# A change to a kernel

A Trainium2 kernel in raw Bass. Each change is traced through the code before it is run; then its result is given, and at the end why.

## The inputs

From the reference program:

~~~python
kernel_name = 'mk_lm_tower_d1_tok_ids1024_r4_ae537c'
~~~

The reference program's inputs, by name, type and shape:

~~~text
x: int32 [2, 2048]
L0_tok_emb_table: float32 [64, 179]
L0_tok_proj_w: float32 [77, 2112]
L0_tok_proj_b: float32 [77]
L0_tok_window: float32 [64]
L0_attn_Wq: float32 [256, 256]
L0_attn_bq: float32 [256]
L0_attn_Wk: float32 [256, 256]
L0_attn_bk: float32 [256]
L0_attn_Wv: float32 [256, 256]
L0_attn_bv: float32 [256]
L0_ffn_router_w: float32 [256, 8]
L0_ffn_router_b: float32 [8]
L0_ffn_w1: float32 [8, 256, 512]
L0_ffn_b1: float32 [8, 512]
L0_ffn_w2: float32 [8, 512, 256]
L0_ffn_b2: float32 [8, 256]
~~~

## The kernel

This version passes the check below. Parts that the changes do not touch are left out, as marked.

~~~python
from contextlib import ExitStack
import numpy as np
import concourse.bass as bass
from concourse import mybir
ALU = mybir.AluOpType
ACT = mybir.ActivationFunctionType
AX = mybir.AxisListType
F32 = mybir.dt.float32
F16 = mybir.dt.float16
BF16 = mybir.dt.bfloat16
I32 = mybir.dt.int32
P = 128
B, L = 2, 2048
TOK = B * L
V, NF, FR = 64, 33, 33
H, DE = 256, 179
DS = H - DE
NFP = 17
KZ = V + FR + 1
GRP, NG = 512, TOK // 512
NT = TOK // P
TPG = GRP // P
WCTX = 2
WIN = GRP + 2 * WCTX
KEYS = P + 2 * WCTX
EVEN = KZ - 2
HW = WIN // 2
OW = H + 8 + 1
E, FF = 8, 512
CAP = 1280
ST = CAP // P
UNIT = 2 * P
UPE = CAP // UNIT
NU = E * UPE
POS = (2 * TOK + E * (UNIT - 1)) // UNIT
BOTH = ((2 * TOK + E * (P - 1)) // P) // 2
SMALL = POS - BOTH
EARLY = 7
EARLY_CHUNKS = 2
RY = 8
AHEAD = 7
BATCH = 4
FT = FF // P
STAGES = 10
EXTRA = 384
KEX = 2 * WCTX
XB = 8
GB = 4
RING = 16
ROW = H + 16
META = E + 1
FAR = 32768.0
CHUNKS = ((0, 2), (2, 2), (4, 2), (6, 2))
EPS = 1e-5
SEGS = 4
SEG = WIN // SEGS
SEG_ROWS = NG // 2 * SEGS
LOW_ON_DVE = (0, 1, 2, 11, 12, 13, 14, 15)
BY_PRODUCT = 2
TINY = 1e-30
FLOOR = -88.0
SEED, SEED_A, SEED_B = 0x5F1FFFF9, 0.703952253, 2.38924456
R_GAIN = 0.375 * SEED_A
DFT_SCALE = 256.0
X_SCALE = 16.0
W_SCALE = 256.0
FRAMES_PER_BANK = 512 // (2 * NFP)
C_DFT = 0
C_IOTA = C_DFT + 4 * NFP
C_PART = C_IOTA + P
C_ID = C_PART + 1
C_TRI = C_ID + P
C_SUM = C_TRI + P
C_ROW97 = C_SUM + 2 * SEG_ROWS - 1
C_TOK = C_ROW97 + KZ
C_PREF = C_TOK + NT
C_BASE = C_PREF + E
C_LIM = C_BASE + E
C_DUMP = C_LIM + E
C_PAD = C_DUMP + 2 * NT
C_BLOCK = C_PAD + ST
C_FULL = C_BLOCK + TPG
C_MORE = C_FULL + NU
C_SOME = C_MORE + NU
C_ROW = C_SOME + NU
C_EXPERT = C_ROW + 1
C_INSIDE = C_EXPERT + 1
NCONST = C_INSIDE + 1
def wait(eng, sem, value):
    if isinstance(value, int) and value <= 0:
        return
    eng.wait_ge(sem, value)
def build(nc, ids_frames, ids_win, window, emb, proj_w, proj_b, wq, wk, wv, bqk, bv, wr, br,
          w1, b1, w2, b2, consts, frames_of, masks, out):
    with ExitStack() as ctx:
        def sb(name, shape, dt=F32):
            return ctx.enter_context(nc.sbuf_tensor(name, shape, dt))
        def sem(name):
            return ctx.enter_context(nc.semaphore(name))
# ... lines 100 to 105 left out
        before = sb("before", [P, E])
# ... lines 107 to 124 left out
        def carve(region, at, parts, dims, dt=F32, first=0):
            size = {F32: 4, I32: 4, F16: 2, BF16: 2}[dt]
            n = int(np.prod(dims))
            words = (n * size + 3) // 4
            ap = region[first:first + parts, at:at + words]
            if dt != F32:
                ap = ap.bitcast(dt)
            if len(dims) > 1:
                names = [f"d{i}" for i in range(len(dims))]
                ap = ap.rearrange(f"p ({' '.join(names)}) -> p {' '.join(names)}",
                                  **{m: d for m, d in zip(names[1:], dims[1:])})
            return ap
# ... lines 137 to 159 left out
        stage += stage[:2 * E - STAGES]
        mask = carve(reg_a, 0, P, [4, TPG, KEYS])
        used = 4 * TPG * KEYS
        def work(parts, dims, dt=F32):
            nonlocal used
            ap = carve(reg_a, used, parts, dims, dt)
            used += (int(np.prod(dims)) * (2 if dt in (F16, BF16) else 4) + 3) // 4
            return ap
        u = work(KZ, [2, WIN])
        gT = work(KZ, [GRP])
        sm = work(P, [TPG, KEYS])
        pr = work(P, [TPG, KEYS])
        zm = carve(reg_a, used - TPG * KEYS, KZ, [2, HW])
        prT = work(P, [GRP])
        prE = work(TPG * KEX, [TPG, 32])
        zm_odd = carve(reg_a, used, KZ, [2, HW])
        ut = work(P, [TPG, KZ])
        utE = work(TPG * KEX, [KZ])
        yT = work(KZ, [GRP])
        inv_std = work(KZ, [2, WIN])
        sd = work(SEG_ROWS, [SEG])
        rinv = work(SEG_ROWS, [SEG])
        nmx = work(P, [TPG])
        psum_row = work(P, [TPG])
        prec = work(P, [TPG])
        warm = work(P, [2])
        uE = work(KZ, [2, TPG * KEX])
        prX = work(P, [TPG * KEX])
        assert used <= 8960
        qT = carve(reg_a, 4 * TPG * KEYS + 2 * WIN, P, [2, B, KZ])
        kT = carve(reg_a, 4 * TPG * KEYS + 2 * WIN + GRP + 2 * TPG * KEYS, P, [2, B, KZ])
        projT = carve(reg_a, 4 * TPG * KEYS + 2 * WIN + 2 * B * KZ, DS, [B * FR])
        cut = 0
        def route(dims, dt=F32):
            nonlocal cut
            ap = carve(reg_r, cut, P, dims, dt)
            cut += int(np.prod(dims))
            return ap
        lg, ex, c1, p2, c2, far, cell = (route([8, E]) for _ in range(7))
        oh = route([2, 8, E])
        both = route([2, 8, E])
        picked, ordered = route([2, 8]), route([2, 8])
        vm, k1, m2_, k2, half = (route([8]) for _ in range(5))
        newly = route([E])
        assert cut <= 896
        stats = sb("stats", [P, NT, 6])
        gap, var2, half_v, seed = (sb(n, [P, NT]) for n in ("gap", "var2", "half_v", "seed"))
        wq_s = carve(reg_p, 0, P, [2, H])
        wk_s = carve(reg_p, 512, P, [2, H])
        wv_s = carve(reg_p, 1024, P, [2, H])
        wr_s = sb("wr_s", [P, 2, E])
        ta = sb("ta", [KZ, B, OW])
        tb = sb("tb", [KZ, B, OW])
        tcT = sb("tcT", [P, 2, B, KZ])
        tvT = sb("tvT", [P, 2, B, KZ])
        ball = sb("ball", [KZ, B, KZ])
        mall = sb("mall", [KZ, B, KZ])
        tmean = sb("tmean", [KZ, 4, B])
        bqk_s = sb("bqk_s", [P, 2, 2])
        br_s = sb("br_s", [P, E])
        win_s = sb("win_s", [P, 1])
        ids_f = carve(reg_h, 7722, P, [B * FR], I32)
        wd = carve(reg_h, 7788, P, [2, 2 * NFP])
        wd_hi = carve(reg_h, 7856, P, [2, 2 * NFP], F16)
        wd16 = carve(reg_h, 7890, P, [2, 2 * NFP], F16)
        bv_s = carve(reg_h, 8192, 1, [H])
        pb_col = carve(reg_h, 8448, DS, [1])
        epsr = sb("epsr", [P, 1])
        tiny = sb("tiny", [P, 1])
        r16 = sb("r16", [P, NT])
        hout = carve(reg_p, 0, P, [2, TPG, H])
        b2s = carve(reg_w, 0, P, [E, H])
        bank = [ctx.enter_context(nc.psum_tensor(f"bank{i}", [P, 512], F32)) for i in range(8)]
        bank_s = [bank[0], bank[1]]
        at_ = 2 * KEYS + 8 * E
        ranks = bank[1][:, 2 * KEYS:at_]
        totals = bank[1][0:NU, at_:at_ + E]
        flags = bank[1][0:NU, at_ + E:at_ + E + NU]
        listed = bank[1][0:1, at_ + E + NU:at_ + E + 4 * NU]
        assert at_ + E + 4 * NU <= 512
        slot_rows = nc.dram_tensor("slot_rows", [E * CAP + 2 * TOK, ROW], F32, kind="Internal").ap()
        slot_x = slot_rows.bitcast(F16)
        inv_dram = nc.dram_tensor("inv_rows", [NG, WIN], F32, kind="Internal").ap()
        ld_con_first = sem("ld_con_first")
        ld_con, ld_ids, ld_emb, ld_pw = sem("ld_con"), sem("ld_ids"), sem("ld_emb"), sem("ld_pw")
        ld_proj, ld_zc, ld_mask = sem("ld_proj"), sem("ld_zc"), sem("ld_mask")
        ld_win, ld_bias = sem("ld_win"), sem("ld_bias")
        ld_stage = [sem(f"ld_stage{k}") for k in range(STAGES)]
        ld_b2 = sem("ld_b2")
        wd_chain, wd_ready, oh_ready = sem("wd_chain"), sem("wd_ready"), sem("oh_ready")
        dft_done, sq_done, m2_done, root_done, mag_done = (sem(n) for n in (
            "dft_done", "sq_done", "m2_done", "root_done", "mag_done"))
        enc_biased, enc_turned = sem("enc_biased"), sem("enc_turned")
        enc_done, t_zero, t_chain, ta_centred = sem("enc_done"), sem("t_zero"), sem("t_chain"), sem("ta_centred")
        tcT_done, tcT_ready = sem("tcT_done"), sem("tcT_ready")
        m_done, m_ready, q_done, k_done, qk_copied, qk_ready = (sem(n) for n in (
            "m_done", "m_ready", "q_done", "k_done", "qk_copied", "qk_ready"))
        v_done, v_chain, tb_centred, b_done, b_ready = (sem(n) for n in (
            "v_done", "v_chain", "tb_centred", "b_done", "b_ready"))
        tvT_done, tvT_ready, lr_done, tabs_ready = (sem(n) for n in (
            "tvT_done", "tvT_ready", "lr_done", "tabs_ready"))
        z_ready, mz_done, zm_ready, zm_used, sd_ready, rinv_ready, inv_landed, one_landed = (sem(n) for n in (
            "z_ready", "mz_done", "zm_ready", "zm_used", "sd_ready", "rinv_ready", "inv_landed", "one_landed"))
        u_ready, g_done, g_ready, s_done, masked = (sem(n) for n in (
            "u_ready", "g_done", "g_ready", "s_done", "masked"))
        spread_done, u_half = sem("spread_done"), sem("u_half")
        exp_done, rec_ready, probs_ready, ut_done, ut_ready, pt_done = (sem(n) for n in (
            "exp_done", "rec_ready", "probs_ready", "ut_done", "ut_ready", "pt_done"))
        prT_ready, mix_done, mix_ready, o_done, hc_ready = (sem(n) for n in (
            "prT_ready", "mix_done", "mix_ready", "o_done", "hc_ready"))
        stats_ready, prE_ready, uE_ready = sem("stats_ready"), sem("prE_ready"), sem("uE_ready")
        hout_ready, scaled, pair_hi, stage_free, stage_free_v = (sem(n) for n in (
            "hout_ready", "scaled", "pair_hi", "stage_free", "stage_free_v"))
        var_chain, r_ready, x_hi, x_lo, rows_sent, fill_ready, filled = (sem(n) for n in (
            "var_chain", "r_ready", "x_hi", "x_lo", "rows_sent", "fill_ready", "filled"))
        rt_chain, second_ready, half_ready, counts_ready, ranks_done, ranks_read, slots_ready = (sem(n) for n in (
            "rt_chain", "second_ready", "half_ready", "counts_ready", "ranks_done", "ranks_read", "slots_ready"))
        l1_done, gelu_done, hi_ready, lo_ready = (sem(n) for n in (
            "l1_done", "gelu_done", "hi_ready", "lo_ready"))
        y_done, y_scaled, y_ready, b2_ready, misc_ready = (sem(n) for n in (
            "y_done", "y_scaled", "y_ready", "b2_ready", "misc_ready"))
        sent_low = [sem(f"sent_low{c}") for c in range(len(CHUNKS))]
        sent_high = [sem(f"sent_high{c}") for c in range(len(CHUNKS))]
        landed = [sem(f"landed{j}") for j in range(XB)]
        meta_landed = [sem(f"meta_landed{j}") for j in range(XB)]
        scattered, run_open = sem("scattered"), sem("run_open")
        ahead_ready, ahead_counted = sem("ahead_ready"), sem("ahead_counted")
        before_ready, totals_done, totals_read, order_ready, listed_done, table_ready = (sem(n) for n in (
            "before_ready", "totals_done", "totals_read", "order_ready", "listed_done", "table_ready"))
        hout_sent = [sem(f"hout_sent{j}") for j in range(2)]
        iota_f = con[:, C_IOTA:C_IOTA + P]
        part_f = con[:, C_PART:C_PART + 1]
        ident = con[:, C_ID:C_ID + P]
        def chunk_tiles(c):
            first, n = CHUNKS[c]
            return range(TPG * first, TPG * (first + n))
        def ended(g):
            return [c for c, (first, n) in enumerate(CHUNKS) if first + n - 1 == g]
        def chunk_of(n):
            return next(c for c in range(len(CHUNKS)) if n in chunk_tiles(c))
        def tiles_of(p):
            return 1 if EARLY <= p < EARLY + SMALL else 2
        def rows_of(p):
            return P * tiles_of(p)
        def tile_number(p, s):
            return 2 * p + s - min(max(p - EARLY, 0), SMALL)
        def tiles_after(p, j):
            s = {1: 0, FT - 1: 1}.get(j, 2)
            tiles = [(p - 1, s)] if p and s < tiles_of(p - 1) else []
            return tiles + [(p, 0), (p, 1)] if (p, j) == (POS - 1, FT - 1) else tiles
        units = con[0:NU, C_IOTA:C_IOTA + NU]
        def unit_values(engine, column, first):
            turn, last = (0, EARLY) if first < EARLY else (1, min(first + BATCH, POS))
            values = nc.values_load_multi_w_load_instructions(
                table[0:1, turn, column, first:last], engines=[engine],
                min_val=0, max_val=(UNIT * (NU - 1), E - 1)[column],
                skip_runtime_bounds_check_because="the table holds places of a sort of NU units and constants")[1]
            return {first + n: value for n, value in enumerate(values)}
        def new_values(p):
            return p == 0 or (p >= EARLY and (p - EARLY) % BATCH == 0)
        w1_v = w1.rearrange("e (k p) f -> p e k f", p=P)
        w2_v = w2.rearrange("e (k p) f -> p e k f", p=P)
        def load_stage(eng, n):
            src, k = ((w1_v, 2), (w2_v, FT))[n % 2]
            eng.dma_start(stage[n].rearrange("p (k c) -> p k c", k=k), src[:, n // 2, :, :]
                          ).then_inc(ld_stage[n % STAGES], 16)
        def pool_lows(n):
            return n - sum(m < n for m in LOW_ON_DVE)
        def wait_stage(eng, n):
            if n in LOW_ON_DVE:
                eng.wait_ge(stage_free_v, LOW_ON_DVE.index(n) + 1)
            else:
                eng.wait_ge(stage_free, pool_lows(n) + 1)
        def wait_weights(eng):
            eng.wait_ge(stage_free, pool_lows(2 * E))
            eng.wait_ge(stage_free_v, len(LOW_ON_DVE))
# ... lines 336 to 339 left out
        def _(sp):
            sp.dma_start(con[:, 0:C_PART], consts[:, 0:C_PART]).then_inc(ld_con_first, 16)
            sp.dma_start(win_s[:, :], window).then_inc(ld_con_first, 16)
            sp.dma_start(ids_f, ids_frames).then_inc(ld_ids, 16)
            for n in range(2):
# ... lines 345 to 349 left out
            sp.dma_start(pb_col, proj_b.rearrange("(p o) -> p o", o=1)).then_inc(ld_pw, 16)
            sp.wait_ge(t_zero, 1)
            for b in range(B):
                sp.dma_start(ta[0:V, b, 0:DE], emb).then_inc(ld_emb, 16)
# ... lines 354 to 371 left out
            for n in range(STAGES, 2 * E):
                wait_stage(sp, n - STAGES)
                load_stage(sp, n)
            def send_inverse(half):
                sp.wait_ge(rinv_ready, half + 1)
                sp.dma_start(inv_dram[half * (NG // 2):(half + 1) * (NG // 2), :].rearrange(
                    "g (s w) -> (g s) w", s=SEGS), rinv).then_inc(rows_sent, 16)
                sp.wait_ge(rows_sent, 16 * (half + 1))
            def spread_inverse(g):
                if g >= BY_PRODUCT + 2:
                    sp.wait_ge(u_ready, g - 1)
                wait(sp, inv_landed, 32 * (g - BY_PRODUCT))
                src = inv_dram[g:g + 1, :]
                sp.dma_start(inv_std[0:EVEN, g % 2, :], src.partition_broadcast(EVEN)).then_inc(inv_landed, 16)
                sp.dma_start(inv_std[EVEN:KZ - 1, g % 2, :], src).then_inc(inv_landed, 16)
            def send_residual(g):
                sp.wait_ge(hout_ready, (g + 1) * TPG)
                sp.dma_start(out[g * TPG:(g + 1) * TPG, :, :].rearrange("t p c -> p t c"),
                             hout[:, g % 2, :, :]).then_inc(hout_sent[g % 2], 16)
            def load_unit(p, ahead):
                if p < XB:
                    sp.wait_ge(o_done, TPG * (p + 1))
                wait(sp, l1_done, FT * (p - ahead + 1))
                b = p % XB
                wait(sp, meta_landed[b], 16 * (p // XB))
                sp.dma_start(meta[:, p, :, :],
                             slot_rows.bitcast(I32)[bass.ds(rows[p], UNIT), H:H + META].rearrange(
                                 "(s p) c -> p s c", p=P)).then_inc(meta_landed[b], 16)
                sp.dma_start_transpose(out=xT[b], in_=slot_x[bass.ds(rows[p], UNIT), 0:2 * H]
                                       ).then_inc(landed[b], 16)
            rows = {}
            def fill(first):
                sp.wait_ge(fill_ready, 2)
                for e in range(first, first + 2):
                    sp.dma_start(slot_rows[e * CAP:(e + 1) * CAP, :].rearrange("(p t) c -> p t c", p=P),
                                 x2w[:, 0:ST, :]).then_inc(filled, 16)
            send_inverse(0)
            spread_inverse(2)
            spread_inverse(3)
            fill(0)
            fill(2)
            send_inverse(1)
            fill(4)
            spread_inverse(4)
            fill(6)
            sp.dma_start(out[NT:NT + ST, :, :].rearrange("t p c -> (t p) c").rearrange(
                "(p t) c -> p t c", p=P), x2w[:, 0:ST, 0:H]).then_inc(filled, 16)
            spread_inverse(5)
            for g in range(NG):
                if g == 2:
                    wait_weights(sp)
                    sp.dma_start(b2s, b2.partition_broadcast(P)).then_inc(ld_b2, 16)
                if g == NG - 2:
                    for c in range(EARLY_CHUNKS):
                        sp.wait_ge(sent_low[c], 16 * len(chunk_tiles(c)))
                        sp.wait_ge(sent_high[c], 16 * len(chunk_tiles(c)))
                    sp.wait_ge(table_ready, 1)
                    rows.update(unit_values(mybir.EngineType.SP, 0, 0))
                    for p in range(3):
                        load_unit(p, 3)
                if g == NG - 1:
                    load_unit(3, 3)
                send_residual(g)
                if g + 6 < NG:
                    spread_inverse(g + 6)
            for p in range(4, EARLY):
                load_unit(p, 3)
            sp.wait_ge(table_ready, 2)
            for p in range(EARLY, POS):
                if new_values(p):
                    rows.update(unit_values(mybir.EngineType.SP, 0, p))
                if p == EARLY:
                    for c in range(EARLY_CHUNKS, len(CHUNKS)):
                        sp.wait_ge(sent_low[c], 16 * len(chunk_tiles(c)))
                        sp.wait_ge(sent_high[c], 16 * len(chunk_tiles(c)))
                load_unit(p, AHEAD)
            sp.wait_ge(scattered, 16 + 16 * tile_number(POS, 0))
        @block.gpsimd
        def _(pool):
            nc.gpsimd.dma_start(br_s[:, :], br.partition_broadcast(P)).then_inc(scattered, 16)
            nc.gpsimd.memset(ta[:, :, :], 0.0).then_inc(t_zero, 1)
            nc.gpsimd.memset(tb[:, :, :], 0.0).then_inc(t_zero, 1)
            nc.gpsimd.memset(sixteen[:, :], X_SCALE).then_inc(t_zero, 1)
            nc.gpsimd.memset(tiny[:, :], TINY / DFT_SCALE ** 2).then_inc(t_zero, 1)
            nc.gpsimd.memset(x2w, 0.0).then_inc(fill_ready, 1)
            def pair_low(n):
                dst = (w1s, w2s)[n % 2]
                pool.wait_ge(pair_hi, n + 1)
                nc.gpsimd.tensor_tensor(dst[:, 1, n // 2, :, :].rearrange("p k c -> p (k c)"), stage[n],
                                        dst[:, 0, n // 2, :, :].rearrange("p k c -> p (k c)"),
                                        ALU.subtract).then_inc(stage_free, 1)
            for n in range(2 * E):
                if n not in LOW_ON_DVE:
                    pair_low(n)
            pool.wait_ge(filled, 16 * (E + 1))
            def send_rows(c, side):
                pool.wait_ge(slots_ready, c + 1)
                for n in chunk_tiles(c):
                    pool.wait_ge(x_lo, n + 1)
                    nc.gpsimd.indirect_dma_start(
                        out=slot_rows,
                        out_offset=bass.IndirectOffsetOnAxis(ap=slots[:, side, n:n + 1], axis=0),
                        in_=x2w[:, n % RING, :], in_offset=None).then_inc((sent_low, sent_high)[side][c], 16)
            for c in range(len(CHUNKS)):
                send_rows(c, 0)
                send_rows(c, 1)
            for j in range(2):
                pool.wait_ge(hout_sent[j], 8 * NG)
            for p in range(POS):
                if p in (0, EARLY):
                    pool.wait_ge(table_ready, 1 if p < EARLY else 2)
                due_seen = pool.value_load(table[0:1, 0 if p < EARLY else 1, 2, p:p + 1], min_val=16,
                                           max_val=16 + 32 * POS)
                pool.wait_ge(scattered, due_seen)
                pool.sem_inc(run_open, 1)
                pool.wait_ge(meta_landed[p % XB], 16 * (p // XB + 1))
                for s in range(tiles_of(p)):
                    pool.wait_ge(y_ready, tile_number(p, s) + 1)
                    nc.gpsimd.indirect_dma_start(
                        out=out.rearrange("t p c -> (t p) c"),
                        out_offset=bass.IndirectOffsetOnAxis(ap=meta[:, p, s, 0:1], axis=0),
                        in_=y[:, p % RY, s, :], in_offset=None, compute_op=ALU.add).then_inc(scattered, 16)
        @block.scalar
        def _(act):
            act.wait_ge(t_zero, 4)
            nc.scalar.activation(warm[:, 0:1], sixteen[:, 0:1], ACT.Sqrt)
            def pair_high(n):
                act.wait_ge(ld_stage[n % STAGES], 16 * (n // STAGES + 1))
                if n >= 2 * E // 2 - 1:
                    act.wait_ge(z_ready, 2)
                if n in LOW_ON_DVE:
                    nc.scalar.activation((w1s, w2s)[n % 2][:, 0, n // 2, :, :].rearrange("p k c -> p (k c)"), stage[n],
                                         ACT.Copy, scale=W_SCALE).then_inc(pair_hi, 1)
                    return
                nc.scalar.activation(stage[n], stage[n], ACT.Copy, scale=W_SCALE).then_inc(scaled, 1)
                act.wait_ge(scaled, pool_lows(n) + 1)
                nc.scalar.activation((w1s, w2s)[n % 2][:, 0, n // 2, :, :].rearrange("p k c -> p (k c)"), stage[n],
                                     ACT.Copy).then_inc(pair_hi, 1)
            for c, (first, n) in enumerate(chunks):
                act.wait_ge(dft_done, c + 1)
                nc.scalar.activation(sq[:, first:first + n, :, :].rearrange("p f r j -> p (f r j)"),
                                     dft_bank[c][:, 0:n * 2 * NFP], ACT.Square).then_inc(sq_done, 1)
            for c, (first, n) in enumerate(chunks):
                act.wait_ge(m2_done, c + 1)
                nc.scalar.activation(root[:, first:first + n, :], m2[:, first:first + n, :], ACT.Sqrt,
                                     scale=1.0 / DFT_SCALE ** 2, bias=tiny[:, 0:1]).then_inc(root_done, 1)
            for n in range(2):
                pair_high(n)
            act.wait_ge(enc_done, 1)
            act.wait_ge(ld_pw, 32)
            nc.scalar.activation(projT, bank[1][0:DS, 0:B * FR], ACT.Identity, bias=pb_col).then_inc(enc_biased, 1)
            for n in range(2, 6):
                pair_high(n)
            def deviations(half):
                act.wait_ge(zm_used, NG // 2 * (half + 1))
                act.wait_ge(misc_ready, 5)
                wait(act, rinv_ready, half)
                nc.scalar.activation(sd, bank[2 + half][0:SEG_ROWS, 0:SEG], ACT.Sqrt, scale=1.0 / H,
                                     bias=epsr[0:SEG_ROWS, 0:1]).then_inc(sd_ready, 1)
            deviations(0)
            act.wait_ge(q_done, 1)
            nc.scalar.activation(qT[:, :, :, :].rearrange("p j b k -> p (j b k)"), bank[6][:, 0:2 * B * KZ],
                                 ACT.Copy).then_inc(qk_copied, 1)
            act.wait_ge(k_done, 1)
            nc.scalar.activation(kT[:, :, :, :].rearrange("p j b k -> p (j b k)"), bank[7][:, 0:2 * B * KZ],
                                 ACT.Copy).then_inc(qk_copied, 1)
            pair_high(6)
            act.wait_ge(b_done, 1)
            nc.scalar.activation(ball[:, :, :].rearrange("p b k -> p (b k)"), bank[4][0:KZ, 0:B * KZ],
                                 ACT.Copy, scale=-H ** -0.5).then_inc(b_ready, 1)
            pair_high(7)
            def copy_g(g):
                act.wait_ge(g_done, g + 1)
                wait(act, s_done, g)
                nc.scalar.activation(gT, bank[4][0:KZ, :], ACT.Copy).then_inc(g_ready, 1)
            def copy_ut(g):
                act.wait_ge(ut_done, g + 1)
                wait(act, mix_done, g)
                nc.scalar.activation(ut.rearrange("p t k -> p (t k)"), bank[5][:, 0:TPG * KZ],
                                     ACT.Copy).then_inc(ut_ready, 1)
                nc.scalar.activation(utE, bank[5][0:TPG * KEX, TPG * KZ:(TPG + 1) * KZ],
                                     ACT.Copy).then_inc(ut_ready, 1)
            def exps(g, t):
                if t == 0:
                    wait(act, pt_done, g)
                act.wait_ge(masked, TPG * g + t + 1)
                nc.scalar.activation(pr[:, t, :], sm[:, t, :], ACT.Exp, bias=nmx[:, t:t + 1], scale=-1.0,
                                     accum_out=psum_row[:, t:t + 1]).then_inc(exp_done, 1)
            def copy_prT(g):
                act.wait_ge(pt_done, g + 1)
                wait(act, mix_done, g)
                nc.scalar.activation(prT, bank[3][:, :], ACT.Copy).then_inc(prT_ready, 1)
            def rows_high(c, tiles):
                act.wait_ge(r_ready, c + 1)
                act.wait_ge(filled, 16 * (E + 1))
                for n in tiles:
                    if n >= RING:
                        old = chunk_of(n - RING)
                        act.wait_ge(sent_low[old], 16 * len(chunk_tiles(old)))
                        act.wait_ge(sent_high[old], 16 * len(chunk_tiles(old)))
                    nc.scalar.activation(x2[:, n % RING, 0:H], hc[:, n, 0:H], ACT.Copy,
                                         scale=r16[:, n:n + 1]).then_inc(x_hi, 1)
            def residual_rows(g, tiles=range(TPG)):
                wait(act, hout_sent[g % 2], 16 * (g // 2))
                for t in tiles:
                    n = TPG * g + t
                    act.wait_ge(hc_ready, n + 1)
                    nc.scalar.activation(hout[:, g % 2, t, :], hc[:, n, 0:H], ACT.Identity,
                                         bias=hc[:, n, OW - 1:OW]).then_inc(hout_ready, 1)
            def route_halves(c):
                n = len(chunk_tiles(c))
                act.wait_ge(second_ready, c + 1)
                nc.scalar.activation(half[:, 0:n], m2_[:, 0:n], ACT.Tanh, scale=-0.5).then_inc(half_ready, 1)
            def evict(g, t):
                n = TPG * g + t
                act.wait_ge(o_done, n + 1)
                nc.scalar.activation(hc[:, n, :], bank[6 + t % 2][:, 0:OW], ACT.Copy).then_inc(hc_ready, 1)
# ... lines 589 to 618 left out
                    copy_ut(g + 1)
                    for c in ended(g - 1):
                        rows_high(c, chunk_tiles(c)[1:3])
                    for c in ended(g - 2):
                        rows_high(c, chunk_tiles(c)[7:])
                    copy_prT(g + 1)
                if not more:
                    residual_rows(g - 1)
                if more2:
                    copy_g(g + 2)
                if more:
                    for c in ended(g - 1):
                        rows_high(c, chunk_tiles(c)[3:6])
                if g == 3:
                    act.wait_ge(ld_b2, 16)
                    nc.scalar.activation(b2s.rearrange("p e c -> p (e c)"), b2s.rearrange("p e c -> p (e c)"),
                                         ACT.Copy, scale=X_SCALE * W_SCALE).then_inc(b2_ready, 1)
                if g == NG - 2:
                    nc.scalar.activation(warm[:, 0:1], epsr[:, :], ACT.Gelu)
            def stages_of_rows(g):
                act.wait_ge(stage_free, pool_lows(2 * E))
                act.wait_ge(stage_free_v, LOW_ON_DVE.index(13 + g) + 1)
            copy_g(0)
            for n in range(8, 11):
                pair_high(n)
            deviations(1)
            nc.scalar.activation(warm[:, 1:2], epsr[:, :], ACT.Exp)
            for t in range(TPG):
                exps(0, t)
            copy_ut(0)
            pair_high(11)
            copy_prT(0)
            copy_g(1)
            pair_high(12)
            pair_high(13)
            for g in range(NG):
                attend(g)
            last = len(CHUNKS) - 1
            def gelu(p, j):
                n = FT * p + j
                act.wait_ge(l1_done, n + 1)
                wait(act, lo_ready, n - GB + 1)
                nc.scalar.activation(gel[:, n % GB, 0:rows_of(p)], bank[(0, 2, 3)[n % 3]][:, 0:rows_of(p)], ACT.Gelu,
                                     bias=b1s[:, bass.ds(expert[p], 1), j:j + 1].rearrange("p e f -> p (e f)"),
                                     scale=1.0 / (X_SCALE * W_SCALE)).then_inc(gelu_done, 1)
            def weighted(p, s):
                n = tile_number(p, s)
                if s == 0:
                    act.wait_ge(meta_landed[p % XB], 16 * (p // XB + 1))
                    if p >= RY:
                        act.wait_ge(run_open, p - RY + UPE + 1)
                act.wait_ge(y_done, n + 1)
                nc.scalar.activation(y[:, p % RY, s, :], bank[4 + n % 4][:, 0:H], ACT.Copy,
                                     scale=metaf[:, p, s, 1:META][:, bass.ds(expert[p], 1)]).then_inc(y_scaled, 1)
            act.wait_ge(ld_bias, 16)
            expert = {}
            for p in range(POS):
                if new_values(p):
                    act.wait_ge(table_ready, 1 if p < EARLY else 2)
                    expert.update(unit_values(mybir.EngineType.Activation, 1, p))
                for j in range(FT):
                    gelu(p, j)
                    if (p, j) == (0, 1):
                        rows_high(last, chunk_tiles(last)[0:2])
                    if (p, j) == (0, 3):
                        route_halves(last)
                    if (p, j) == (1, 0):
                        rows_high(last, chunk_tiles(last)[2:4])
                    if (p, j) == (1, 1):
                        rows_high(last, chunk_tiles(last)[4:6])
                    if (p, j) == (1, 2):
                        rows_high(last, chunk_tiles(last)[6:])
                    if (p, j) == (1, 3):
                        residual_rows(NG - 1)
                    for tile in tiles_after(p, j):
                        weighted(*tile)
        @block.vector
        def _(dve):
            chain = {}
            def then(ins, s):
                chain[id(s)] = chain.get(id(s), 0) + 1
                ins.then_inc(s, 1)
                dve.wait_ge(s, chain[id(s)])
            dve.wait_ge(ld_con_first, 32)
            wdf = wd.rearrange("p a b -> p (a b)")
            then(nc.vector.tensor_scalar(wdf, con[:, C_DFT:C_DFT + 4 * NFP], win_s[:, 0:1], DFT_SCALE,
                                         ALU.mult, ALU.mult), wd_chain)
            then(nc.vector.tensor_copy(wd_hi.rearrange("p a b -> p (a b)"), wdf), wd_chain)
            nc.vector.tensor_copy(wd16[0:V, :, :], wd_hi[0:V, :, :]).then_inc(wd_ready, 1)
            nc.vector.tensor_tensor(wd16[V:P, :, :], wd[V:P, :, :], wd_hi[V:P, :, :],
                                    ALU.subtract).then_inc(wd_ready, 1)
            dve.wait_ge(ld_ids, 16)
            for first, n in chunks:
                nc.vector.tensor_tensor(
                    onehot[:, first:first + n, :],
                    ids_f[:, first:first + n].unsqueeze(2).to_broadcast([P, n, V]),
                    con[:, C_IOTA:C_IOTA + V].unsqueeze(1).to_broadcast([P, n, V]),
                    ALU.is_equal).then_inc(oh_ready, 1)
            for c, (first, n) in enumerate(chunks):
                dve.wait_ge(sq_done, c + 1)
                nc.vector.tensor_tensor(m2[:, first:first + n, :], sq[:, first:first + n, 0, :],
                                        sq[:, first:first + n, 1, :], ALU.add).then_inc(m2_done, 1)
            for c, (first, n) in enumerate(chunks):
                dve.wait_ge(root_done, c + 1)
                nc.vector.scalar_tensor_tensor(mag[:, first:first + n, :], m2[:, first:first + n, :], 0.0,
                                               root[:, first:first + n, :], ALU.is_gt, ALU.mult).then_inc(mag_done, 1)
            dve.wait_ge(ld_win, 32)
            dve.wait_ge(ld_con, 16)
            for n in range(2):
                nc.vector.tensor_scalar(zall[0:V, n * (NG // 2):(n + 1) * (NG // 2), :].rearrange("p g w -> p (g w)"),
                                        ids[n], part_f[0:V, :], None, ALU.is_equal).then_inc(z_ready, 1)
            nc.vector.memset(epsr[:, :], EPS).then_inc(misc_ready, 1)
            nc.vector.tensor_copy(tri_b[:, :], con[:, C_TRI:C_TRI + P]).then_inc(misc_ready, 1)
            nc.vector.memset(ones_b[:, :], 1.0).then_inc(misc_ready, 1)
            nc.vector.tensor_copy(base_b[:, :], con[:, C_BASE:C_BASE + E]).then_inc(misc_ready, 1)
            nc.vector.memset(before[:, :], 0.0).then_inc(misc_ready, 1)
            dve.wait_ge(fill_ready, 1)
            nc.vector.tensor_copy(x2i[:, 0:ST, H], con[:, C_PAD:C_PAD + ST]).then_inc(fill_ready, 1)
            def pair_low(n):
                dst = (w1s, w2s)[n % 2]
                dve.wait_ge(pair_hi, n + 1)
                nc.vector.scalar_tensor_tensor(dst[:, 1, n // 2, :, :].rearrange("p k c -> p (k c)"), stage[n], W_SCALE,
                                               dst[:, 0, n // 2, :, :].rearrange("p k c -> p (k c)"),
                                               ALU.mult, ALU.subtract).then_inc(stage_free_v, 1)
            for n in range(2):
                pair_low(n)
            dve.wait_ge(ld_emb, 32)
            dve.wait_ge(t_zero, 4)
            dve.wait_ge(enc_turned, 1)
            then(nc.vector.tensor_copy(ta[V:V + FR, :, DE:H],
                                       bank[2][V:V + FR, 0:B * DS].rearrange("p (b d) -> p b d", b=B)), t_chain)
            def centre(tab_ap, src, m, chain_sem, done):
                then(nc.vector.tensor_reduce(tmean[:, m, :], src, AX.X, ALU.add), chain_sem)
                then(nc.vector.tensor_scalar(tmean[:, m + 1, :], tmean[:, m, :], 1.0 / H, None,
                                             ALU.mult), chain_sem)
                nc.vector.tensor_tensor(tab_ap[:, :, 0:H], src,
                                        tmean[:, m + 1, :].unsqueeze(2).to_broadcast([KZ, B, H]),
                                        ALU.subtract).then_inc(done, 1)
                nc.vector.tensor_copy(tab_ap[:, :, OW - 1], tmean[:, m + 1, :]).then_inc(done, 1)
            centre(ta, ta[:, :, 0:H], 0, t_chain, ta_centred)
            dve.wait_ge(tcT_done, 1)
            nc.vector.tensor_copy(tcT[:, :, :, :].rearrange("p k b z -> p (k b z)"),
                                  bank[4][:, 0:2 * B * KZ]).then_inc(tcT_ready, 1)
            dve.wait_ge(m_done, 1)
            nc.vector.tensor_copy(mall[:, :, :].rearrange("p b k -> p (b k)"), bank[5][0:KZ, 0:B * KZ]).then_inc(m_ready, 1)
            pair_low(2)
            dve.wait_ge(ld_zc, 32)
            def times_z(g):
                dve.wait_ge(mz_done, g + 1)
                if g >= 2:
                    dve.wait_ge(zm_used, g - 1)
                bk, to = ((0, zm), (6, zm_odd))[g % 2]
                for hf in range(2):
                    nc.vector.tensor_tensor(to[:, hf, :], bank[bk + hf][0:KZ, 0:HW],
                                            zall[:, g, hf * HW:(hf + 1) * HW], ALU.mult).then_inc(zm_ready, 1)
            def invert(half):
                dve.wait_ge(sd_ready, half + 1)
                wait(dve, rows_sent, 16 * half)
                wait(dve, spread_done, 2 * BY_PRODUCT * half)
                nc.vector.reciprocal(rinv, sd).then_inc(rinv_ready, 1)
            for g in range(4):
                times_z(g)
            invert(0)
            dve.wait_ge(qk_copied, 2)
            dve.wait_ge(ld_proj, 16 * 6)
            for n, dst in enumerate((qT, kT)):
                nc.vector.tensor_copy(dst[:, :, :, KZ - 1],
                                      bqk_s[:, n, :].unsqueeze(2).to_broadcast([P, 2, B])).then_inc(qk_ready, 1)
            def firsts(tokens):
                return tokens[:, KEX:WIN].rearrange("k (t c) -> k t c", c=P)[:, :, P - KEX:P]
            def normed(g):
                wait(dve, ut_done, g - 1)
                dve.wait_ge(inv_landed, 32 * (g - BY_PRODUCT + 1))
                nc.vector.tensor_tensor(uE[:, g % 2, :].rearrange("k (t c) -> k t c", c=KEX),
                                        firsts(zall[:, g, :]), firsts(inv_std[:, g % 2, :]), ALU.mult).then_inc(uE_ready, 1)
                nc.vector.tensor_tensor(u[:, g % 2, :], zall[:, g, :], inv_std[:, g % 2, :], ALU.mult).then_inc(u_ready, 1)
            def normed_by_product(g):
                for hf, spread in enumerate((bank[2], bank[5])):
                    cols = slice(hf * HW, (hf + 1) * HW)
                    dve.wait_ge(spread_done, 2 * g + hf + 1)
                    nc.vector.tensor_tensor(u[0:KZ - 1, g, cols], zall[0:KZ - 1, g, cols], spread[0:KZ - 1, 0:HW],
                                            ALU.mult).then_inc((u_half, u_ready)[hf], 1)
                dve.wait_ge(one_landed, 32)
                dve.wait_ge(u_half, g + 1)
                dve.wait_ge(u_ready, g + 1)
                nc.vector.tensor_copy(uE[:, g, :].rearrange("k (t c) -> k t c", c=KEX),
                                      firsts(u[:, g, :])).then_inc(uE_ready, 1)
            def scores(g):
                dve.wait_ge(s_done, g + 1)
                wait(dve, exp_done, TPG * g)
                for t in range(TPG):
                    nc.vector.tensor_tensor_reduce(
                        out=sm[:, t, :], in0=bank_s[t // 2][:, (t % 2) * KEYS:(t % 2 + 1) * KEYS],
                        in1=mask[:, g % 4, t, :], scale=1.0, scalar=3e38, op0=ALU.add, op1=ALU.min,
                        accum_out=nmx[:, t:t + 1]).then_inc(masked, 1)
            def probs(g):
                dve.wait_ge(exp_done, TPG * (g + 1))
                nc.vector.reciprocal(prec, psum_row).then_inc(rec_ready, 1)
                dve.wait_ge(rec_ready, g + 1)
                nc.vector.tensor_tensor(prX.rearrange("p (t c) -> p t c", c=KEX), pr[:, :, P:KEYS],
                                        prec.unsqueeze(2).to_broadcast([P, TPG, KEX]), ALU.mult).then_inc(probs_ready, 1)
                nc.vector.tensor_tensor(pr[:, :, 0:P], pr[:, :, 0:P], prec.unsqueeze(2).to_broadcast([P, TPG, P]),
                                        ALU.mult).then_inc(probs_ready, 1)
            def last_keys(g):
                dve.wait_ge(pt_done, g + 1)
                wait(dve, mix_done, g)
                nc.vector.tensor_tensor(
                    prE, bank[7][0:TPG * KEX, EXTRA:EXTRA + 32].unsqueeze(1).to_broadcast([TPG * KEX, TPG, 32]),
                    con[0:TPG * KEX, C_BLOCK:C_BLOCK + TPG].unsqueeze(2).to_broadcast([TPG * KEX, TPG, 32]),
                    ALU.mult).then_inc(prE_ready, 1)
            def spreads(g, tiles):
                for t in tiles:
                    n = TPG * g + t
                    dve.wait_ge(hc_ready, n + 1)
                    nc.vector.bn_stats(stats[:, n, :], hc[:, n, 0:H]).then_inc(stats_ready, 1)
# ... lines 834 to 836 left out
            def var_step(ins):
                ins.then_inc(var_chain, 1)
                var_steps[0] += 1
                return var_steps[0]
            def step(ins):
                ins.then_inc(rt_chain, 1)
                rt_steps[0] += 1
                return rt_steps[0]
# ... lines 845 to 872 left out
            def over_e(v, n):
                return v[:, 0:n].unsqueeze(2).to_broadcast([P, n, E])
            def over_t(col, n):
                return con[:, col:col + E].unsqueeze(1).to_broadcast([P, n, E])
# ... lines 877 to 968 left out
            def own_key(keys, to):
                done = step(tt(under, keys, diagonal, ALU.mult))
                dve.wait_ge(rt_chain, done)
                done = step(red(to, under, AX.X, ALU.add))
                dve.wait_ge(rt_chain, done)
            def rank_keys():
                step(tt(under, key, mine.to_broadcast([NU, NU]), ALU.is_lt))
                done = step(tt(run_under, key, run_key.to_broadcast([NU, NU]), ALU.is_lt))
                dve.wait_ge(rt_chain, done)
                step(red(place, under, AX.X, ALU.add))
                done = step(red(run_place, run_under, AX.X, ALU.add))
                dve.wait_ge(rt_chain, done)
            def of_units(column):
                return con[0:NU, column:column + NU].rearrange("u (e j) -> u e j", j=UPE)
# ... lines 983 to 1041 left out
            def copy_table(turn):
                dve.wait_ge(listed_done, turn + 1)
                if turn == 0:
                    step(copy(early_key, flags))
                copy(table[0:1, turn, :, :].rearrange("o c u -> o (c u)"), listed).then_inc(table_ready, 1)
            def rows_low(c, tiles):
                for n in tiles:
                    dve.wait_ge(x_hi, n + 1)
                    row = x2[:, n % RING, :]
                    stt(row[:, H:2 * H], hc[:, n, 0:H], r16[:, n:n + 1], row[:, 0:H],
                        ALU.mult, ALU.subtract).then_inc(x_lo, 1)
# ... lines 1053 to 1112 left out
            def pair(p, j):
                n = FT * p + j
                if j == 0:
                    wait(dve, y_done, tile_number(p - 1, 0) if p > 1 else 0)
                dve.wait_ge(gelu_done, n + 1)
                cols = slice(0, rows_of(p))
                ts(hT[:, p % 2, 0, j, cols], gel[:, n % GB, cols], X_SCALE, None, ALU.mult).then_inc(hi_ready, 1)
                dve.wait_ge(hi_ready, n + 1)
                stt(hT[:, p % 2, 1, j, cols], gel[:, n % GB, cols], X_SCALE, hT[:, p % 2, 0, j, cols],
                    ALU.mult, ALU.subtract).then_inc(lo_ready, 1)
            def biased(p, s):
                dve.wait_ge(y_scaled, tile_number(p, s) + 1)
                stt(y[:, p % RY, s, :], b2s[:, bass.ds(expert[p], 1), :].rearrange("p e c -> p (e c)"),
                    metaf[:, p, s, 1:META][:, bass.ds(expert[p], 1)], y[:, p % RY, s, :],
                    ALU.mult, ALU.add).then_inc(y_ready, 1)
# ... lines 1128 to 1214 left out
            def sums(g):
                half, row = g // (NG // 2), g % (NG // 2) * SEGS
                pe.wait_ge(zm_ready, 2 * (g + 1))
                for n in range(SEGS):
                    at_ = C_SUM + SEG_ROWS - 1 - row - n
                    last = mm(bank[2 + half][0:SEG_ROWS, 0:SEG], con[0:KZ, at_:at_ + SEG_ROWS],
                              (zm, zm_odd)[g % 2][:, n // 2, n % 2 * SEG:(n % 2 + 1) * SEG],
                              start=(row + n == 0), stop=(row + n == SEG_ROWS - 1))
                last.then_inc(zm_used, 1)
            def values():
                pe.wait_ge(u_half, BY_PRODUCT)
                for b in range(B):
                    for kt in range(2):
                        mm(bank[2][0:KZ, b * H:(b + 1) * H], tcT[:, kt, b, :], wv_s[:, kt, :],
                           start=(kt == 0), stop=False)
                    last = mm(bank[2][0:KZ, b * H:(b + 1) * H], con[0:1, C_ROW97:C_ROW97 + KZ], bv_s[0:1, :],
                              start=False, stop=True)
                last.then_inc(v_done, 1)
            def turn_values():
                pe.wait_ge(tb_centred, 2)
                pe.wait_ge(ut_ready, 2)
                for kt in range(2):
                    for b in range(B):
                        at_ = (kt * B + b) * KZ
                        last = nc.tensor.transpose(bank[5][:, at_:at_ + KZ], tb[:, b, kt * P:(kt + 1) * P],
                                                   ident[0:KZ, 0:KZ])
                last.then_inc(tvT_done, 1)
            def router_tables():
                pe.wait_ge(tvT_ready, 1)
                for n, src in enumerate((tcT, tvT)):
                    for b in range(B):
                        at_ = (n * B + b) * E
                        for kt in range(2):
                            last = mm(bank[6][0:KZ, at_:at_ + E], src[:, kt, b, :], wr_s[:, kt, :],
                                      start=(kt == 0), stop=(kt == 1))
                last.then_inc(lr_done, 1)
# ... lines 1251 to 1265 left out
            def spread_product(g):
                pe.wait_ge(rinv_ready, 1)
                wait(pe, u_ready, g)
                for hf, spread in enumerate((bank[2], bank[5])):
                    for n in range(2):
                        row = g * SEGS + 2 * hf + n
                        last = mm(spread[0:KZ - 1, n * SEG:(n + 1) * SEG],
                                  ident[0:SEG_ROWS, row:row + 1].to_broadcast([SEG_ROWS, KZ - 1]), rinv,
                                  start=True, stop=True)
                    last.then_inc(spread_done, 1)
# ... lines 1276 to 1284 left out
            def table_times_u(g):
                pe.wait_ge(u_ready, g + 1)
                pe.wait_ge(u_half, min(g + 1, BY_PRODUCT))
                pe.wait_ge(one_landed, 32)
                pe.wait_ge(b_ready, 1)
                wait(pe, g_ready, g)
                mm(bank[4][0:KZ, :], ball[:, g // (NG // B), :], u[:, g % 2, WCTX:WCTX + GRP], start=True, stop=True).then_inc(g_done, 1)
# ... lines 1292 to 1304 left out
            def turn_u(g):
                wait(pe, ut_ready, 2 * g)
                pe.wait_ge(u_ready, max(g + 1, BY_PRODUCT))
                pe.wait_ge(uE_ready, g + 1)
                for t in range(TPG):
                    nc.tensor.transpose(bank[5][:, t * KZ:(t + 1) * KZ], u[:, g % 2, t * P:(t + 1) * P],
                                        ident[0:KZ, 0:KZ])
                nc.tensor.transpose(bank[5][0:TPG * KEX, TPG * KZ:(TPG + 1) * KZ], uE[:, g % 2, :],
                                    ident[0:KZ, 0:KZ]).then_inc(ut_done, 1)
# ... lines 1314 to 1325 left out
            def mix(g):
                pe.wait_ge(prT_ready, g + 1)
                pe.wait_ge(ut_ready, 2 * (g + 1))
                wait(pe, mix_ready, g)
                for t in range(TPG):
                    mm(bank[2][0:KZ, t * P:(t + 1) * P], ut[:, t, :], prT[:, t * P:(t + 1) * P],
                       start=(t == 0), stop=False)
                pe.wait_ge(prE_ready, g + 1)
                mm(bank[2][0:KZ, :].rearrange("k (t q) -> k t q", q=P)[:, :, P - 32:P], utE, prE,
                   start=False, stop=True).then_inc(mix_done, 1)
            def residual(g, tiles=range(TPG)):
                pe.wait_ge(mix_ready, g + 1)
                if g == 0:
                    pe.wait_ge(tabs_ready, 2)
                ta_b, tb_b = ta[:, g // (NG // B), :], tb[:, g // (NG // B), :]
                for t in tiles:
                    wait(pe, hc_ready, TPG * g + t - 1)
                    mm(bank[6 + t % 2][:, 0:OW], zall[:, g, WCTX + t * P:WCTX + (t + 1) * P], ta_b,
                       start=True, stop=False)
                    mm(bank[6 + t % 2][:, 0:OW], yT[:, t * P:(t + 1) * P], tb_b, start=False,
                       stop=True).then_inc(o_done, 1)
# ... lines 1347 to 1364 left out
            def count_early():
                pe.wait_ge(before_ready, EARLY_CHUNKS)
                pe.wait_ge(masked, TPG * (NG - 1))
                mm(totals, ones_b[:, 0:NU], before_b[:, :], start=True, stop=True).then_inc(totals_done, 1)
            def count_late():
                tiles = chunk_tiles(len(CHUNKS) - 1)
                pe.wait_ge(counts_ready, len(CHUNKS))
                mm(totals, ones_b[:, 0:NU], before_b[:, :], start=True, stop=False)
                for n in tiles:
                    last = mm(totals, ones_b[:, 0:NU], counts[:, n, :], start=False, stop=(n == tiles[-1]))
                last.then_inc(totals_done, 1)
            def count_ahead():
                pe.wait_ge(ahead_ready, 1)
                pe.wait_ge(ranks_read, len(CHUNKS))
                mm(flags, ones_b[0:NU, 0:NU], ahead_b[:, :], start=True, stop=True).then_inc(ahead_counted, 1)
            def list_units(turn):
                pe.wait_ge(order_ready, turn + 1)
                pe.wait_ge(ranks_read, 2 if turn == 0 else len(CHUNKS))
                if turn == 0:
                    mm(flags, early_sign[:, :], con[0:NU, C_ID:C_ID + NU], start=True, stop=True)
                for n, column in enumerate((con[0:NU, C_ROW:C_ROW + 1], con[0:NU, C_EXPERT:C_EXPERT + 1], due[:, :])):
                    last = mm(listed[:, n * NU:(n + 1) * NU], column, turns[:, :], start=True, stop=True)
                last.then_inc(listed_done, 1)
# ... lines 1388 to 1439 left out
            def layer2(p, s):
                n = tile_number(p, s)
                pe.wait_ge(lo_ready, FT * (p + 1))
                wait(pe, y_scaled, n - 3)
                for f in range(FT):
                    for hp, wp in ((0, 0), (0, 1), (1, 0)):
                        last = mm(bank[4 + n % 4][:, 0:H], hT[:, p % 2, hp, f, s * P:(s + 1) * P],
                                  w2s[:, wp, bass.ds(expert[p], 1), f, :].rearrange("p e c -> p (e c)"),
                                  start=(f == 0 and hp == 0 and wp == 0), stop=(f == FT - 1 and hp == 1))
                last.then_inc(y_done, 1)
# ... lines 1450 to 1466 left out
def constants():
# ... lines 1468 to 1478 left out
    con[:, C_DFT:C_DFT + 4 * NFP] = np.tile(dft.reshape(V, -1), (2, 1))
# ... lines 1480 to 1523 left out
def kernel(**inputs):
# ... lines 1525 to 1530 left out
    ids_frames = np.ascontiguousarray(
        np.tile(np.stack([padded[:, f * V:f * V + V] for f in range(FR)], 1).reshape(B * FR, V).T, (2, 1)))
# ... lines 1533 to 1540 left out
    arrays = {
        "ids_frames": ids_frames, "ids_win": ids_win, "window": np.tile(a["L0_tok_window"].reshape(V, 1), (2, 1)),
# ... lines 1543 to 1549 left out
    aps = [nc.dram_tensor(name, v.shape, mybir.dt.from_np(v.dtype), kind="ExternalInput").ap()
           for name, v in arrays.items()]
    out = nc.dram_tensor("out", (NT + ST, P, H), F32, kind="ExternalOutput").ap()
# ... lines 1553 to 1556 left out
~~~

## The check

Each version is built for the chip and then run in the instruction-level simulator with its race detector on. The run must end, and the outputs must be finite and agree with the reference within bounds. A version can fail by a data race, a semaphore race, a deadlock, NaN or inf, wrong values, a read of memory that it has not written, or a refusal by the build. The simulator fills memory that was never written with NaN and refuses most reads of bytes that still belong to an earlier tile. The race detector takes semaphore waits and drains, with what follows from them, as order. Queue order serves between TensorE's matmuls and transposes, except in the row-tile case below; on another engine it does not order a compute instruction's write after an earlier compute instruction's read, whatever the distance. It also counts as data races, when nothing orders them, two engines on one PSUM bank and 32-partition quadrant, reads included; two matmuls from different row tiles of one tiling mode into one bank and quadrant; and two Pool instructions in which different Q7 cores both read or both write the same 16 partitions, the cores being counted from each operand's start partition. A wait on an engine's compute instruction covers its earlier compute instructions. Most reads of SBUF or PSUM bytes last written under another tensor's name are refused, padding included.

## Change 1, to the kernel above

~~~diff
--- before.py
+++ after.py
@@ -452,7 +452,6 @@
             nc.gpsimd.memset(ta[:, :, :], 0.0).then_inc(t_zero, 1)
             nc.gpsimd.memset(tb[:, :, :], 0.0).then_inc(t_zero, 1)
             nc.gpsimd.memset(sixteen[:, :], X_SCALE).then_inc(t_zero, 1)
-            nc.gpsimd.memset(tiny[:, :], TINY / DFT_SCALE ** 2).then_inc(t_zero, 1)
             nc.gpsimd.memset(x2w, 0.0).then_inc(fill_ready, 1)
             def pair_low(n):
                 dst = (w1s, w2s)[n % 2]
@@ -699,6 +698,7 @@
                 chain[id(s)] = chain.get(id(s), 0) + 1
                 ins.then_inc(s, 1)
                 dve.wait_ge(s, chain[id(s)])
+            nc.vector.memset(tiny[:, :], TINY / DFT_SCALE ** 2).then_inc(t_zero, 1)
             dve.wait_ge(ld_con_first, 32)
             wdf = wd.rearrange("p a b -> p (a b)")
             then(nc.vector.tensor_scalar(wdf, con[:, C_DFT:C_DFT + 4 * NFP], win_s[:, 0:1], DFT_SCALE,
~~~

### Trace

1. The diff in order.
 - Hunk 1 (gpsimd block): removes `nc.gpsimd.memset(tiny[:, :], TINY / DFT_SCALE ** 2).then_inc(t_zero, 1)`. It touches SBUF tensor `tiny` [P, 1] F32 and semaphore `t_zero`.
 - Hunk 2 (vector block): adds `nc.vector.memset(tiny[:, :], TINY / DFT_SCALE ** 2).then_inc(t_zero, 1)` before `dve.wait_ge(ld_con_first, 32)`. Same buffer, value and semaphore, on another engine.

2. Legality of the new instruction. `tiny` is SBUF, fp32, 128 partitions by 1 column. A VectorE memset to SBUF is used elsewhere, as in `nc.vector.memset(epsr[:, :], EPS)`. It has no input and needs no space beyond what existed. It is legal for engine and memory.

3. Who reads `tiny`, and under what order? The printed reader is the ACT Sqrt with `bias=tiny[:, 0:1]`. ACT first runs `act.wait_ge(t_zero, 4)`. The increments are now three on Pool (`ta`, `tb`, `sixteen`) and one on DVE (`tiny`), total 4. A value of 4 needs all four, so `tiny` and `sixteen` are both written before ACT goes on. That read is closed by the count of 4.

4. Could the DVE wait on its own increment block? `dve.wait_ge(t_zero, 4)` stands much later, before `then(nc.vector.tensor_copy(ta[V:V + FR, :, DE:H], ...` . The DVE increment is the first instruction of its block and waits for nothing. Pool's three memsets also have no prior wait. The value 4 is reached; nothing deadlocks there.

5. The remaining printed wait is SP's: `sp.wait_ge(t_zero, 1)`, followed by `sp.dma_start(ta[0:V, b, 0:DE], emb).then_inc(ld_emb, 16)` for b = 0, 1. Before the change, which increment met value 1? All four came from Pool in its issue sequence, the first being `memset(ta)`. Value 1 then stood for the completion of the `ta` memset.

6. After the change, which increment meets value 1? Pool issues a DMA for `br_s`, then memsets `ta`, [KZ, B, OW] = 98 partitions by 2 × 265 = 530 fp32 elements. DVE issues a memset of one element per partition as its first instruction, with no wait before it. Nothing orders the two engines at this point: `ld_con_first` is only DVE's later wait, and Pool waits on nothing. Either increment may be the first.
 - Trip with Pool first: `t_zero` = 1 after `ta` is zeroed, and the SP load is safe.
 - Trip with DVE first: `t_zero` = 1 while Pool is still zeroing `ta`, and SP passes.
 The second is the likelier, given 1 element against 530 and the Pool DMA in front.

7. Does another line hold SP back until `ta` is cleared? The SP lines printed before the wait are loads of `con`, `win_s`, `ids_f`, `pb_col` and a short loop, partly left out. The printed ones contain no wait on Pool. A DMA issue has no link to Pool's memset. The question stays open on the printed lines, so the suspicion holds: the wait at 1 can be met by two unordered increments on different engines.

8. Consequence on bytes. `ta[0:64, b, 0:179]` is written by the emb DMA and by the Pool memset. With value 1 supplied by DVE, the two writes are unordered. The embedding rows may then be partly zeroed, since the later `dve.wait_ge(ld_emb, 32)` and `dve.wait_ge(t_zero, 4)` only show that both finished, not which came last. So a data race follows from the semaphore fault.

9. The other Pool neighbours: `fill_ready` is raised by `memset(x2w)` and then by DVE after `dve.wait_ge(fill_ready, 1)`, so those two increments are ordered, unlike the new pair. `tb` and `sixteen` are guarded by waits at 4 and are unchanged. The Trainium skill's overview states that engines run in parallel and synchronise only through semaphores, which leaves no hidden order between the DVE and Pool memsets.

10. Weighing. The count at 4 is complete, so no deadlock and no unwritten read of `tiny`. The fault is the wait at 1 on `t_zero`, which either the DVE or the Pool increment can satisfy on any schedule. The root and first-met fault is this ambiguous wait; the overlap on `ta` is its result and could be the one reported instead. The forecast is a semaphore race, with a data race next.

Verdict before the run: it fails with a semaphore race (chance of passing: 3 in 100).

### Result

The version failed with a semaphore race.

~~~text
SemaphoreRace: SP (I-62) waits for semaphore $132 t_zero >= 1, which can be met by DVE (I-4540) (incremented it to 1) and also by Pool (I-802) (incremented it to 2), Pool (I-803) (incremented it to 3), Pool (I-804) (incremented it to 4): on hardware the wait may pass after either.
~~~

## Trying a fix

Step 6 found it: SP (I-62) waits for `t_zero` >= 1, met by DVE (I-4540) or by Pool, whose I-802 is likely `memset(ta)`. The DVE increment must follow Pool's three; `dve.wait_ge(t_zero, 3)` before the `tiny` memset restores that order for every wait on `t_zero`.

~~~diff
--- before.py
+++ after.py
@@ -699,4 +699,5 @@
                 ins.then_inc(s, 1)
                 dve.wait_ge(s, chain[id(s)])
+            dve.wait_ge(t_zero, 3)
             nc.vector.memset(tiny[:, :], TINY / DFT_SCALE ** 2).then_inc(t_zero, 1)
             dve.wait_ge(ld_con_first, 32)
~~~

With the added wait, values 1 to 3 can come only from Pool in its own order, and value 4 only from DVE afterwards. SP's wait again means that `ta` is cleared. Pool's three memsets wait for nothing, so DVE cannot deadlock, and the total stays 4 for ACT and DVE. DVE starts its other work behind Pool, which only adds order. The small remaining risk is a fault in a left-out line. Chance of passing: 95 in 100.

The patched version passed the check.

The run confirms that Pool's increments before DVE's close the race; it was not run on a chip. "must follow Pool's three" is too strong: for SP's wait at 1, following the first is enough. The patch cures the fault but adds more order than needed: the whole DVE block now starts behind Pool's three memsets, an overlap given up. Wait and memset could stand just before the loop on `sq_done`, untested.

## Why change 1 failed

The check's rule decides: a wait below the full count must not be one that either of two unordered increments can meet. Before the change, Pool's issue order protected these lines, as it was the only source of `t_zero` and cleared `ta` first.

A chip can be harmed. The Trainium skill's overview page says that engines run in parallel and synchronise only through semaphores, so, unless a left-out SP line before the wait holds it back, SP may start the load while Pool is still zeroing `ta`, and later zeros can overwrite embedding rows. The damage itself is not run.

The trace in hindsight. The forecast was right, and steps 5 and 6 decided it. The result settles the doubt of step 6, since DVE's increment did come first in that run. Step 10 is false in "can satisfy on any schedule": on one given schedule only the engine that increments first meets the wait; the ambiguity lies across schedules. Step 7 rested partly on left-out SP lines. The message shows that none of them removes the ambiguity of this wait. The overlap on `ta` named in step 8 is absent from the patched version, where only Pool's `ta` memset can meet SP's wait at 1.

To carry over. When one of several increments of a shared semaphore moves to another engine, check every wait below the full count, since a partial count that named one engine's first instruction can now be met by the other's.
